# A change to a kernel

A Trainium2 kernel in raw Bass. Each change is traced through the code before it is run; then its result is given, and at the end why.

## The inputs

From the reference program:

~~~python
kernel_name = 'mk_seq_preln_d1_jaxref_r4_f8d974'
~~~

The reference program's inputs, by name, type and shape:

~~~text
L0_attn_x: float32 [4, 1024, 256]
L0_attn_ln_g: float32 [256]
L0_attn_ln_b: float32 [256]
L0_attn_Wq: float32 [256, 1024]
L0_attn_Wk: float32 [256, 1024]
L0_attn_Wv: float32 [256, 1024]
L0_attn_Wo: float32 [1024, 256]
L0_ffn_w1: float32 [1024, 256]
L0_ffn_b1: float32 [1024]
L0_ffn_w2: float32 [256, 1024]
L0_ffn_b2: float32 [256]
~~~

## The kernel

This version passes the check below. Parts that the changes do not touch are left out, as marked.

~~~python
from contextlib import ExitStack
import concourse.bass as bass
from concourse import mybir
P = 128
ALU = mybir.AluOpType
ACT = mybir.ActivationFunctionType
AX = mybir.AxisListType
F32 = mybir.dt.float32
F16 = mybir.dt.float16
BATCH, SEQ, DM = 4, 1024, 256
HEADS, HD, RANK = 16, 64, 8
CHUNK = P
CPB = SEQ // CHUNK
NCH = BATCH * CPB
PAIRS = HEADS // 2
QUADS = 4
KT = DM // P
HALF = HD // 2
FF = 1024
FT = FF // P
BANK = 512
NBANKS = 8
RIDGE, LN_EPS, SCALE, DECAY = 1e-4, 1e-5, 0.125, 0.9
GROUPS = (1, 1) + (2,) * 15
FIRST = tuple(sum(GROUPS[:g]) for g in range(len(GROUPS)))
TURNS = tuple(range(NCH))
BANKS = dict(T=1, KL=1, LG=1, KT=1, KA=1, KB=1, VA=1, VB=1, G=2, FT=2, FB=1, QT=1, SP=1, SX=1, SV=2, S=1, U=2, W=2, Y=2, YT=1, Z=1, ZT=1, BQ=1, BO=1,
             NB=1, AU=1, AT=1, Y3=1, HID=2, OUT=1)
PE_WEIGHT = dict(T=.31, KL=1.72, LG=.55, KT=1.72, KA=1.72, KB=1.72, VA=1.72, VB=1.72, G=1.9, FT=.93, FB=.45, QT=1.25, SP=1.25, SX=1.3, SV=1.46, S=.75, U=1.1,
                 W=1.1, Y=.8, YT=.45, Z=.75, ZT=.5, BQ=1.87, BO=1.87, NB=.57, AU=.95, AT=.95, Y3=.35, HID=1.87, OUT=1.85)
ACT_WEIGHT = dict(T=.95, KL=.65, LG=.35, KC=.65, KT=.65, KA=.65, KB=.65, VA=.65, VB=.65, G=1.35, FT=1.1, FB=.4, QT=.65, SP=.65, SX=2.4, SV=.95, S=.45, U=2.1,
                  W=1.2, Y=.9, YT=1.0, Z=.45, ZT=.55, BQ=.65, BO=.65, NB=.45, Y3=.45, GE0=2.2, GE1=2.2)
DVE_WEIGHT = dict(AU=.75, AT=1.4, X3=.45, Y3=.5, OUT=.95)
POOL_WEIGHT = dict(LO0=1.25, LO1=1.25)
SMALL = ("SP", "SX", "SV", "S", "U", "W", "Y", "YT", "Z", "ZT", "NB", "Y3")
FFN_PIECES = 11
QUERIES_FROM = 16
EARLY = 0
LN_WEIGHT = 1.75
MIX_FROM = 22
ALONE = 2.2
TURNS_AFTER = (5, 6, 7, 8)
LOAD = dict(LC=7.5, LS=7.5, LU=6.0, LF=5.0)
DVE_BEHIND = 1.2
def pivot_weight(t):
    return .65 + .00204 * HALF * (HALF - 1 - t)
def plan():
    order, where, before = [], {}, {}
    held = [None] * NBANKS
    taken = [0] * NBANKS
    free = [0.0] * NBANKS
    now = dict(pe=0.0, act=0.0, dve=5.0, pool=5.0)
    at = {}
    staged, sweep_order, pivots = [], [], {}
    waiting = [(0, b) for b in range(BATCH)]
    open_at = {}
    small_at, spread_at, mask_at, small_done = {}, {}, {}, {}
    norms = list(range(len(GROUPS)))
    latest = [""]
    def advance_dve():
        while True:
            while norms and now["dve"] <= now["pe"] + 4.0:
                g = norms[0]
                behind = FIRST[g] < sum(1 for c in range(NCH) if ("T", c) in where) + 4
                if staged and staged[0][1] <= now["dve"] + 1.0 and not behind:
                    break
                norms.pop(0)
                order.append(("LN", g))
                now["dve"] = max(now["dve"], now["pe"] - 2.0) + LN_WEIGHT * GROUPS[g] + .6
                for c in range(FIRST[g], FIRST[g] + GROUPS[g]):
                    at["LN", c] = now["dve"]
            for b, t in list(small_at.items()):
                if t <= now["pe"]:
                    del small_at[b]
                    order.append(("SML", b))
                    order.append(("MSTORE", b))
                    now["dve"] = max(now["dve"], t) + 8.0
                    spread_at[b] = now["dve"] + 3.0
            for b, t in list(spread_at.items()):
                if t <= now["pe"]:
                    del spread_at[b]
                    order.append(("MI", b))
                    mask_at[b] = now["pe"] + 4.0
            for b, t in list(mask_at.items()):
                if t <= now["pe"]:
                    del mask_at[b]
                    order.append(("MB", b))
                    small_done[b] = now["pe"] + 3.0
            ripe = [s for s in waiting if open_at.get(s, 1e9) <= now["pe"]]
            if ripe and len(staged) < 2:
                s = min(ripe, key=lambda s: s[1] + 1.5 * s[0])
                waiting.remove(s)
                sweep_order.append(s)
                j = len(sweep_order) - 1
                order.append(("SLOAD", j))
                staged.append((j, now["pe"] + 10.5))
                pivots[j] = 0
            if not staged:
                now["dve"] = max(now["dve"], now["pe"])
                return
            j, loaded = staged[0]
            start = max(now["dve"], loaded)
            if start > now["pe"] + DVE_BEHIND:
                return
            t = pivots[j]
            order.append(("PIV", (j, t)))
            now["dve"] = start + pivot_weight(t)
            pivots[j] += 1
            if pivots[j] == HALF:
                now["dve"] += .6
                order.append(("SSTORE", j))
                staged.pop(0)
                which, b = sweep_order[j]
                at["swept", which, b] = now["dve"] + 6.0
                if which == 0:
                    waiting.append((1, b))
    def follows(step, c):
        return dict(T=[("LN", c)], KL=[("T", c)], LG=[("KL", c)], KT=[("T", c)], KA=[("T", c)], KB=[("T", c)], VA=[("T", c)], VB=[("T", c)], G=[("VB", c)], SP=[("LC", c)], SX=[("SP", c)],
                    SV=[("SX", c)], S=[("LS", c)], U=[("S", c)], W=[("U", c // 2), ("LU", c // 2)] if step == "W" else [],
                    Y=[("W", 2 * c + 1)] if step == "Y" else [], YT=[("Y", c)], Z=[("YT", c)], BQ=[("YT", c)], ZT=[("Z", c)], BO=[("ZT", c)],
                    NB=[("LF", c), ("small", TURNS[c] // CPB)] if step == "NB" else [],
                    AU=[("NB", c)], AT=[("AU", c)], Y3=[("X3", c)], HID=[("Y3", c)], OUT=[("LO1", c)]).get(step, [])
    def frees(step, c):
        return dict(LC=[("SP", c - 1), ("SV", c - 2)], SP=[("SX", c - 2)], SX=[("SV", c - 1)], LS=[("U", c - 1)], LU=[("W", 2 * c - 1)],
                    S=[("U", c - 1)], U=[("W", 2 * c - 1)], W=[("Z", c // 2 - 1)], Y=[("YT", c - 1)], YT=[("BQ", c - 1)], Z=[("ZT", c - 1)], ZT=[("BO", c - 1)],
                    NB=[("AU", c - 2)]).get(step, [])
    def ready(step, c):
        return max([0.0] + [at.get(e, 1e9) for e in follows(step, c)] + [0.0 if e in where or e[1] < 0 else 1e9 for e in frees(step, c)])
    def bank(n):
        def key(k):
            t = max(free[k:k + n])
            beside = max(free[k ^ 1], now["pe"]) if n == 1 else 0.0
            return max(t, now["pe"]), -beside, k
        return min(range(0, NBANKS, n), key=key)
    def can_start(step, c):
        n = BANKS[step]
        k = bank(n)
        return max([now["pe"], ready(step, c)] + free[k:k + n])
    def put(step, c):
        order.append((step, c))
        if step in BANKS:
            n = BANKS[step]
            k = bank(n)
            now["pe"] = can_start(step, c) + PE_WEIGHT[step] * (ALONE if step in SMALL and latest[0] in SMALL else 1)
            latest[0] = step
            before[step, c] = [u for i, u in enumerate(held[k:k + n]) if u and u not in held[k:k + i]]
            where[step, c] = (k, taken[k])
            taken[k] += 1
            held[k:k + n] = [(step, c)] * n
            if step in ACT_WEIGHT:
                now["act"] = max(now["act"], now["pe"] + .15) + ACT_WEIGHT[step]
                end = now["act"] + .15
                if step in DVE_WEIGHT:
                    now["dve"] = max(now["dve"], end) + DVE_WEIGHT[step]
                    end = now["dve"] + .15
            elif step == "HID":
                end = 1e9
            else:
                now["dve"] = max(now["dve"], now["pe"] + .15) + DVE_WEIGHT[step]
                end = now["dve"] + .15
            at[step, c] = end
            free[k:k + n] = [end] * n
        elif step in ACT_WEIGHT:
            now["act"] = max(now["act"], now["pe"]) + ACT_WEIGHT[step]
            at[step, c] = now["act"] + .1
            if step == "GE1":
                k = where["HID", c][0]
                free[k:k + 2] = [now["act"] + .2] * 2
        elif step == "X3":
            now["dve"] = max(now["dve"], at["AT", c] + 1.5) + DVE_WEIGHT[step]
            at[step, c] = now["dve"] + .1
        elif step in POOL_WEIGHT:
            now["pool"] = max(now["pool"], at["GE" + step[-1], c]) + POOL_WEIGHT[step]
            at[step, c] = now["pool"] + .1
        elif step in LOAD:
            at[step, c] = now["pe"] + LOAD[step]
        if step == "SV" and c % half_batch == half_batch - 1:
            open_at[1, c // half_batch] = at["SV", c] + .5
        elif step == "LG" and c % CPB == CPB - 1:
            open_at[0, c // CPB] = at["LG", c] + .5
        elif step == "G" and c % CPB == CPB - 1 and c >= EARLY:
            open_at[0, c // CPB] = at["G", c] + .5
        elif step == "BO" and c % half_batch == half_batch - 1:
            order.append(("MLOAD", c // half_batch))
            small_at[c // half_batch] = at["Z", c] + 7.0
        advance_dve()
        for b in small_done:
            at["small", b] = small_done[b]
    half_batch = CPB // 2
    turns = len(TURNS)
    extra = [("FA", n) for n in range(FFN_PIECES)] + [("FT", n) for n in range(4)] + [("FB", 0)]
    turned = [("QT", n) for n in range(4)]
    main = [] if EARLY else [("T", 0)]
    for c in range(NCH):
        if c < EARLY and c % CPB == 0:
            main += [("T", c), ("KL", c)]
            for n in range(c + 1, c + CPB):
                main += [("T", n), ("KL", n), ("LG", n - 1)]
            main.append(("LG", c + CPB - 1))
        for step in ("KC", "KT", "VA", "VB", "T", "G") if c < EARLY else ("KA", "KB", "VA", "VB", "T", "G"):
            if step != "T" or EARLY <= c + 1 < NCH:
                main.append((step, c + (step == "T")))
            if c and extra:
                main.append(extra.pop(0))
            if c >= QUERIES_FROM and turned and step == "VA":
                main.append(turned.pop(0))
    def every(*steps, part=slice(None)):
        return [(step, e) for e in range(NCH // 2)[part] for step in steps]
    schur = [every("LC", "SP", "SX", "SV", part=slice(n, None, 2)) for n in range(2)]
    loads = [every("LS"), every("LU")]
    lead = [(step, 2 * e + n) if step == "W" else (step, e) for e in range(NCH // 2) for step, n in (("S", 0), ("U", 0), ("W", 0), ("W", 1))]
    tail = every("Y", "YT", "Z", "BQ", "ZT", "BO")
    turn = []
    for r in range(-4, turns + 3):
        for step, n in (("LF", r + 4), ("LO1", r - 1), ("AT", r + 1), ("LR", r + 3), ("OUT", r - 2), ("X3", r + 1), ("NB", r + 2),
                        ("HID", r), ("GE0", r), ("AU", r + 2), ("LO0", r), ("Y3", r + 1), ("GE1", r)):
            if 0 <= n < turns:
                turn.append((step, n))
    def settle(stream):
        while stream and stream[0][0] not in BANKS:
            step, c = stream[0]
            if step in ("LC", "LS", "LU"):
                if at.get(("swept", 0 if step == "LC" else 1, c // half_batch), 1e9) > now["pe"]:
                    return
                if ready(step, c) > now["pe"]:
                    return
            elif step == "LF" and ("BO", TURNS[c] // 2) not in where:
                return
            put(*stream.pop(0))
    streams = loads + schur + [main, tail, lead, turn]
    mixed = loads + schur + [tail, lead, main, turn]
    def pause():
        now["pe"] += .25
        advance_dve()
        for b in small_done:
            at["small", b] = small_done[b]
    while any(streams):
        for stream in streams:
            settle(stream)
        mix = not main or main[0][1] >= MIX_FROM
        able = [stream for stream in (mixed if mix else streams) if stream and stream[0][0] in BANKS
                and can_start(*stream[0]) <= now["pe"] + .25]
        if turn in able and turn[0][0] == "NB" and sum(("swept", w, b) in at for w in range(2) for b in range(BATCH)
                                                                         ) < TURNS_AFTER[TURNS[turn[0][1]] // CPB]:
            able.remove(turn)
        if not able:
            pause()
            continue
        large = [stream for stream in able if stream[0][0] not in SMALL]
        stream = large[0] if latest[0] in SMALL and large else able[0]
        put(*stream.pop(0))
    return order, sweep_order, where, before
ORDER, SWEEPS, WHERE, BEFORE = plan()
def build(nc, x, ln_g, ln_b, Wq, Wk, Wv, Wo, w1, b1, w2, b2, out):
    x_chunks = x.rearrange("b s d -> (b s) d").rearrange("(c p) d -> p c d", p=P)
    out_chunks = out.rearrange("b s d -> (b s) d").rearrange("(c p) d -> c p d", p=P)
    def scratch(name, shape):
        return nc.dram_tensor(name, shape, F32, kind="Internal").ap()
    res_d = scratch("res_d", [NCH, P, DM])
    gc_d = scratch("gc_d", [P, NCH, PAIRS, 3 * HALF])
    lead_in_d = scratch("lead_in_d", [NCH, HEADS, HALF, HALF])
    lead_d = scratch("lead_d", [BATCH, P, HALF, HD])
    comp_d = scratch("comp_d", [BATCH, P, HALF, HD])
    r_d = scratch("r_d", [NCH, P, PAIRS, HALF])
    sv_d = scratch("sv_d", [NCH, P, PAIRS // 2, 3 * HALF])
    f_d = scratch("f_d", [NCH, P, 2 * DM])
    m_d = scratch("m_d", [NCH, P, HALF])
    minv_d = scratch("minv_d", [BATCH, P, RANK, RANK])
    with ExitStack() as ctx:
        def sb(name, shape, dt=F32):
            return ctx.enter_context(nc.sbuf_tensor(name, shape, dt))
        def sem(name):
            return ctx.enter_context(nc.semaphore(name))
        psum = ctx.enter_context(nc.psum_tensor("psum", [P, NBANKS * BANK], F32))
        wkv = sb("wkv", [P, 2, KT, HEADS * HD])
        wqt = sb("wqt", [P, PAIRS, DM])
        wo = sb("wo", [P, PAIRS, DM])
        s1t = sb("s1t", [P, KT, FF], F16)
        s2t = sb("s2t", [P, FT, DM], F16)
        ident = sb("ident", [P, P])
        ident16 = sb("ident16", [P, P], F16)
        ones = sb("ones", [P, P])
        gain = sb("gain", [P, KT])
        bias = sb("bias", [P, KT])
        b1c = sb("b1c", [P, FT])
        b2r = sb("b2r", [P, DM])
        alpha1 = sb("alpha1", [P, FT])
        alpha2 = sb("alpha2", [P, KT])
        alpha2r = sb("alpha2r", [P, DM])
        half_neg = sb("half_neg", [P, 4])
        xhat = sb("xhat", [P, NCH, DM])
        xnt = xhat[:].rearrange("p c (t r) -> p c t r", r=P)
        stats = sb("stats", [P, 4, 6])
        mv = sb("mv", [P, 4, 2])
        spread = sb("spread", [P, 2, 4])
        rstd = sb("rstd", [P, 2, 4])
        work = sb("work", [P, 2, HALF, HD])
        outer = sb("outer", [P, (HALF - 1) * HALF])
        rd = sb("rd", [P, HALF])
        kv = sb("kv", [P, 2, HEADS * HD])
        gc = sb("gc", [P, 2, PAIRS, 3 * HALF])
        gl = sb("gl", [P, 2, PAIRS, HALF])
        gl0 = kv[:, 0].rearrange("p (c n) -> p c n", n=P)
        schur_mem = sb("schur_mem", [P, 4 * PAIRS * 3 * HALF + 2 * PAIRS * HD])
        gct = schur_mem[:, 0:4 * PAIRS * 3 * HALF].rearrange("p (e c h n) -> p e c h n", e=2, c=2, h=PAIRS)
        lp = schur_mem[:, 4 * PAIRS * 3 * HALF:].rearrange("p (c h n) -> p c h n", c=2, h=PAIRS)
        w1n = schur_mem[:, 0:FT * DM].rearrange("p (t d) -> p t d", d=DM)
        w2n = schur_mem[:, FT * DM:FT * DM + KT * FF].rearrange("p (t h) -> p t h", h=FF)
        pt = sb("pt", [P, 2, 2, PAIRS, HALF])
        xg = pt[:].rearrange("p e c h n -> p (e c h n)").rearrange("p (a k d) -> p a k d", a=2, k=2)
        lt = sb("lt", [P, 2, PAIRS, HALF])
        sv = sb("sv", [P, 2, PAIRS // 2, 3 * HALF])
        lps = sb("lps", [P, 2, PAIRS // 2, HD])
        vv = sb("vv", [P, 2, PAIRS // 2, HD])
        rr = sb("rr", [P, 2, PAIRS, HD])
        cu = sb("cu", [P, 2, 2, PAIRS // 2, HD])
        st = sb("st", [P, 2, PAIRS // 2, HALF])
        wmem = sb("wmem", [P, 2 * PAIRS * (2 * HD + HALF)])
        w = wmem[:, 0:2 * PAIRS * (HD + HALF)].rearrange("p (c k n) -> p c k n", c=2, n=HD + HALF)
        wt = wmem[:, 2 * PAIRS * (HD + HALF):].rearrange("p (c k n) -> p c k n", c=2, n=HD)
        wq = wmem[:, 0:KT * HEADS * HD].rearrange("p (t h) -> p t h", t=KT)
        absw = cu[:].rearrange("p u c s n -> p (u c s n)")
        zm = sb("zm", [P, 2, HD + HALF])
        zt = sb("zt", [P, 2 * QUADS * 2 * HALF])
        thin = sb("thin", [P, 2, 4 * HD])
        late = sb("late", [P, CPB * BANK])
        keys = late[:].rearrange("p (c n) -> p c n", n=BANK)
        fac = late[:, 0:4 * DM].rearrange("p (c n) -> p c n", n=2 * DM)
        msw = sb("msw", [P, RANK, 2 * RANK])
        mouter = sb("mouter", [P, (RANK - 1) * RANK])
        mrd = sb("mrd", [P, RANK])
        mprod = outer[:, 0:RANK ** 3].rearrange("p (a b c) -> p a b c", a=RANK, b=RANK)
        minv = sb("minv", [P, RANK, RANK])
        mi = sb("mi", [P, 2, CPB, RANK])
        own = sb("own", [P, QUADS])
        mblock = sb("mblock", [P, 2, CPB, HALF])
        fl = late[:, 4 * DM:10 * DM].rearrange("p (a n) -> p a n", n=2 * DM)
        nb = late[:, 10 * DM:12 * DM].rearrange("p (a n) -> p a n", n=DM)
        state = sb("state", [P, 2, KT * DM])
        lng = state[:].rearrange("p a (k d) -> p a k d", k=2)
        resl = sb("resl", [P, 2, DM])
        ht = late[:, 12 * DM:16 * DM]
        x2, x3 = (sb(name, [P, DM])[:] for name in ("x2", "x3"))
        x2b = sb("x2b", [P, 4, DM])
        diag = x2b[:, 0].rearrange("p (t n) -> p t n", n=P)
        st3 = sb("st3", [P, 6])
        mv3 = sb("mv3", [P, 2])
        ve3 = sb("ve3", [P, 1])
        rs3 = sb("rs3", [P, 1])
        y3t = sb("y3t", [P, 2, KT, P], F16)
        hsplit = sb("hsplit", [P, 2, 2, FT, P], F16)
        yo = sb("yo", [P, 2, DM])
        filled = [sem(f"filled{k}") for k in range(NBANKS)]
        drained = [sem(f"drained{k}") for k in range(NBANKS)]
        consts_loaded = sem("consts_loaded")
        qkv_loaded = [sem(f"qkv_loaded{n}") for n in range(3)]
        wo_loaded = sem("wo_loaded")
        ffw_loaded = sem("ffw_loaded")
        b1_loaded = sem("b1_loaded")
        b2_loaded = sem("b2_loaded")
        eye_ready, consts_ready, cleared = sem("eye_ready"), sem("consts_ready"), sem("cleared")
        eyes_placed = sem("eyes_placed")
        abs_done, sign_done, alpha_done, diag_done = sem("abs_done"), sem("sign_done"), sem("alpha_done"), sem("diag_done")
        eye16_done = sem("eye16_done")
        x_loaded = [sem(f"x_loaded{n}") for n in range(2)]
        ln_step, spread_ready, rstd_ready = sem("ln_step"), sem("spread_ready"), sem("rstd_ready")
        hat_done, res_ready = sem("hat_done"), sem("res_ready")
        res_stored = [sem(f"res_stored{n}") for n in range(2)]
        gc_stored = [sem(f"gc_stored{n}") for n in range(2)]
        lead_in_stored = [sem(f"lead_in_stored{n}") for n in range(2)]
        keys_placed = sem("keys_placed")
        work_cleared = sem("work_cleared")
        sweep_loaded = [sem(f"sweep_loaded{j}") for j in range(len(SWEEPS))]
        swept, inverted = sem("swept"), sem("inverted")
        sweep_stored = [sem(f"sweep_stored{j}") for j in range(len(SWEEPS))]
        schur_loaded = [sem(f"schur_loaded{n}") for n in range(2)]
        r_stored = [sem(f"r_stored{n}") for n in range(2)]
        sv_stored = sem("sv_stored")
        solve_loaded, sides_loaded = sem("solve_loaded"), sem("sides_loaded")
        f_stored = sem("f_stored")
        ms_stored = sem("ms_stored")
        own_ready, m_blocked = sem("own_ready"), sem("m_blocked")
        m_cleared, m_loaded, m_step, m_inverted = sem("m_cleared"), sem("m_loaded"), sem("m_step"), sem("m_inverted")
        minv_stored = sem("minv_stored")
        mi_loaded = [sem(f"mi_loaded{b}") for b in range(BATCH)]
        fac_loaded = [sem(f"fac_loaded{n}") for n in range(3)]
        res_loaded = [sem(f"res_loaded{n}") for n in range(2)]
        state_done = sem("state_done")
        x2_done, x2b_done, ln3_step = sem("x2_done"), sem("x2b_done"), sem("ln3_step")
        ve3_ready, rs3_ready, x3_ready = sem("ve3_ready"), sem("rs3_ready"), sem("x3_ready")
        y3_high = sem("y3_high")
        gelu_done, high_done, low_done = sem("gelu_done"), sem("high_done"), sem("low_done")
        scaled, o_done = sem("scaled"), sem("o_done")
        out_stored = [sem(f"out_stored{n}") for n in range(2)]
        block = ctx.enter_context(nc.Block())
        def wait(eng, s, value):
            if value > 0:
                eng.wait_ge(s, value)
        def is_filled(step, c):
            k, n = WHERE[step, c]
            return filled[k], n + 1
        def is_drained(step, c):
            k, n = WHERE[step, c]
            return drained[k], n + 1
        def place(step, c):
            k = WHERE[step, c][0]
            return psum[:, BANK * k:BANK * (k + BANKS[step])]
        def fill(step, c):
            return filled[WHERE[step, c][0]]
        def drain(step, c):
            return drained[WHERE[step, c][0]]
        def pieces(t, width):
            return t.rearrange("p (h n) -> p h n", n=width)
        def rows(q):
            return slice(HALF * q, HALF * (q + 1))
        def side(a):
            return slice(HD * a, HD * (a + 1))
        def y2(c, q, n):
            return w[:, c, QUADS * n + q, HD:]
        def z_columns(c, q, n):
            at = HALF * (2 * (QUADS * c + q) + n)
            return zt[:, at:at + HALF]
        HALF_BATCH = CPB // 2
        J = {s: j for j, s in enumerate(SWEEPS)}
        SWEEP_DMAS = (1, 4)
        PIV = 3
        PER_SWEEP = 1 + PIV * (HALF - 1) + 1
        @block.sync
        def _(sp):
# ... lines 430 to 489 left out
            def load_factors(r):
                c = TURNS[r]
                sp.wait_ge(f_stored, 16 * (c // 2 + 1))
                if r >= 3:
                    sp.wait_ge(*is_filled("AU", r - 3))
                sp.dma_start(fl[:, r % 3], f_d[c]).then_inc(fac_loaded[r % 3], 16)
            def load_residual(r):
                if r == 0:
                    for m in range(2):
                        sp.wait_ge(res_stored[m], 16 * len(GROUPS[m::2]))
                if r >= 2:
                    sp.wait_ge(*is_drained("AT", r - 2))
                sp.dma_start(resl[:, r % 2], res_d[TURNS[r]]).then_inc(res_loaded[r % 2], 16)
            for step, c in ORDER:
# ... lines 504 to 530 left out
                elif step == "BO":
                    sp.wait_ge(*is_drained("BQ", c))
                    sp.wait_ge(*is_drained("BO", c))
                    sp.dma_start(f_d[2 * c:2 * c + 2].rearrange("c p n -> p c n"), fac[:]).then_inc(f_stored, 16)
                elif step == "LF":
                    load_factors(c)
                elif step == "LR":
                    load_residual(c)
                elif step == "MI":
# ... lines 540 to 543 left out
                    for q in range(QUADS):
                        for u in range(QUADS):
                            at = HALF * q + RANK * u
                            sp.dma_start(mi[at:at + RANK, c % 2], src[q, u]).then_inc(mi_loaded[c], 16)
                elif step == "OUT":
                    sp.wait_ge(o_done, c + 1)
                    sp.dma_start(out_chunks[TURNS[c]], yo[:, c % 2]).then_inc(out_stored[c % 2], 16)
# ... lines 551 to 553 left out
        def _(pool):
            def load_x(g):
                pool.dma_start(xg[:, g % 2, 0:GROUPS[g]], x_chunks[:, FIRST[g]:FIRST[g] + GROUPS[g]]
                               ).then_inc(x_loaded[g % 2], 16)
# ... lines 558 to 607 left out
            def store_sweep(j):
                which, b = SWEEPS[j]
                pool.wait_ge(inverted, j + 1)
                pool.dma_start((lead_d, comp_d)[which][b], work[:, j % 2]).then_inc(sweep_stored[j], 16)
            def load_small(b):
                if b:
                    pool.wait_ge(m_inverted, b)
                nc.gpsimd.memset(msw[:, :, RANK:], 0.0).then_inc(m_cleared, 1)
                pool.wait_ge(m_cleared, 2 * b + 1)
                flat = msw[:].rearrange("p i n -> p (i n)")
                nc.gpsimd.memset(flat[:, RANK::2 * RANK + 1], 1.0).then_inc(m_cleared, 1)
                pool.wait_ge(ms_stored, 16 * HALF_BATCH * (b + 1))
                src = m_d[CPB * b:CPB * (b + 1)].rearrange("c (q u i) n -> u (c q) i n", q=QUADS, u=QUADS)
                for u in range(QUADS):
                    pool.dma_start(msw[rows(u), :, 0:RANK], src[u][:, :, RANK * u:RANK * (u + 1)]).then_inc(m_loaded, 16)
            def store_small(b):
                pool.wait_ge(m_inverted, b + 1)
                pool.dma_start(minv_d[b], minv[:]).then_inc(minv_stored, 16)
            def block_small(b):
                if b == 0:
                    pool.wait_ge(own_ready, 1)
                pool.wait_ge(mi_loaded[b], 256)
                if b >= 2:
                    pool.wait_ge(*is_filled("NB", CPB * (b - 1) - 1))
                for u in range(QUADS):
                    nc.gpsimd.tensor_scalar(mblock[:, b % 2, :, RANK * u:RANK * (u + 1)], mi[:, b % 2], own[:, u:u + 1], None, ALU.mult
                                            ).then_inc(m_blocked, 1)
            def biased(r):
                if r == 0:
                    pool.wait_ge(b2_loaded, 16)
                    pool.wait_ge(*is_filled("FB", 0))
                pool.wait_ge(*is_drained("AT", r))
                wait(pool, o_done, r - 3)
                nc.gpsimd.tensor_tensor(x2b[:, r % 4], x2, b2r[:], ALU.add).then_inc(x2b_done, 1)
            def low(r, n):
                if n == 0:
                    pool.wait_ge(high_done, r + 1)
                else:
                    pool.wait_ge(*is_drained("HID", r))
                t = slice(4 * n, 4 * n + 4)
                nc.gpsimd.tensor_tensor(hsplit[:, r % 2, 1, t].rearrange("p t r -> p (t r)"), ht[:, BANK * n:BANK * (n + 1)],
                                        hsplit[:, r % 2, 0, t].rearrange("p t r -> p (t r)"), ALU.subtract
                                        ).then_inc(low_done, 1)
            for step, c in ORDER:
                if step == "LN":
                    norm(c)
                elif step == "QT" and c == 3:
                    pool.wait_ge(*is_filled("QT", 3))
                    nc.gpsimd.memset(w[:, :, :, HD:], 0.0).then_inc(cleared, 1)
# ... lines 657 to 664 left out
                elif step == "MB":
                    block_small(c)
                elif step == "AT":
                    pool.wait_ge(ve3_ready, c + 1)
                    nc.gpsimd.tensor_tensor(rs3[:], ve3[:], half_neg[:, 0:1], ALU.pow).then_inc(rs3_ready, 1)
                    biased(c)
                elif step == "LO0":
                    low(c, 0)
                elif step == "LO1":
                    low(c, 1)
        @block.scalar
        def _(act):
            def query_weights(n):
                act.wait_ge(*is_filled("QT", n))
                nc.scalar.mul(wqt[:, 2 * n:2 * n + 2].rearrange("p h d -> p (h d)"), place("QT", n), SCALE
                              ).then_inc(drain("QT", n), 1)
            def place_eyes():
                act.wait_ge(eye_ready, 2)
                act.wait_ge(cleared, 2)
                for a in range(2):
                    sl = rows(2 * a + 1)
                    eye = ident[sl, sl].unsqueeze(1).broadcast_to([HALF, 2 * PAIRS, HALF])
                    nc.scalar.copy(rr[sl, :, :, HALF:].rearrange("p a h n -> p (a h) n"), eye).then_inc(eyes_placed, 1)
                    nc.scalar.copy(lt[sl].rearrange("p a h n -> p (a h) n"), eye).then_inc(eyes_placed, 1)
# ... lines 689 to 712 left out
            def normalized(c):
                if c == 0:
                    act.wait_ge(consts_loaded, 32)
                act.wait_ge(*is_filled("T", c))
                for t in range(KT):
                    ins = nc.scalar.activation(xnt[:, c, t], place("T", c)[:, P * t:P * (t + 1)], ACT.Identity,
                                               scale=gain[:, t:t + 1], bias=bias[:, t:t + 1])
                ins.then_inc(drain("T", c), 1)
            def early_keys(c):
                act.wait_ge(*is_filled("KL", c))
                if c >= CPB:
                    act.wait_ge(keys_placed, c - CPB + 1)
                    act.wait_ge(*is_filled("LG", c - CPB))
                nc.scalar.copy(keys[:, c % CPB], place("KL", c)).then_inc(drain("KL", c), 1)
            def early_gram(c):
                act.wait_ge(*is_filled("LG", c))
                if c >= CPB:
                    act.wait_ge(*is_filled("G", CPB - 1))
                nc.scalar.copy(gl0[:, c % CPB], place("LG", c)[:, 0:P]).then_inc(drain("LG", c), 1)
            def by_halves(c):
                return kv[:, 0].rearrange("p (h u e) -> p h u e", u=2, e=HALF)
            def place_keys(c):
                if c % CPB == 0:
                    for n in range(2):
                        act.wait_ge(lead_in_stored[n], 16 * (c + CPB) // 2)
                else:
                    act.wait_ge(*is_filled("G", c - 1))
                act.wait_ge(*is_drained("KL", c))
                nc.scalar.copy(by_halves(c)[:, :, 0], pieces(keys[:, c % CPB], HALF)).then_inc(keys_placed, 1)
            def late_keys(c):
                act.wait_ge(*is_filled("KT", c))
                nc.scalar.copy(by_halves(c)[:, :, 1], pieces(place("KT", c), HALF)).then_inc(drain("KT", c), 1)
            def projected(step, c, n, half):
                act.wait_ge(*is_filled(step, c))
                if c:
                    act.wait_ge(*is_filled("G", c - 1))
                nc.scalar.copy(kv[:, n, BANK * half:BANK * (half + 1)], place(step, c)).then_inc(drain(step, c), 1)
            def gram(c):
                act.wait_ge(*is_filled("G", c))
                wait(act, gc_stored[c % 2], 16 * (c // 2))
                src = pieces(place("G", c), P)
                if c >= EARLY:
                    wait(act, lead_in_stored[c % 2], 16 * EARLY // 2 + 32 * ((c - EARLY) // 2))
                    nc.scalar.copy(gl[:, c % 2], src[:, :, 0:HALF])
                nc.scalar.copy(gc[:, c % 2], src[:, :, HALF:]).then_inc(drain("G", c), 1)
            def signs(n):
                act.wait_ge(*is_filled("FT", n))
                if n < 2:
                    dst = s1t[:, n]
                else:
                    dst = s2t[:, 4 * (n - 2):4 * (n - 1)].rearrange("p t d -> p (t d)")
                nc.scalar.copy(dst, place("FT", n)).then_inc(drain("FT", n), 1)
            def leading_inverse(e):
                act.wait_ge(*is_filled("SP", e))
                if e < 2:
                    act.wait_ge(res_ready, len(GROUPS))
                wait(act, r_stored[e % 2], 16 * (e // 2))
                nc.scalar.copy(pt[:, e % 2].rearrange("p c h n -> p (c h n)"), place("SP", e)).then_inc(drain("SP", e), 1)
            def crosses(e):
                act.wait_ge(*is_filled("SX", e))
                if e:
                    act.wait_ge(*is_filled("SV", e - 1))
                src = place("SX", e)
                for a in range(2):
                    nc.scalar.mul(lt[rows(2 * a)].rearrange("p c h n -> p (c h n)"), src[rows(2 * a)], -1.0)
                for a in range(2):
                    ins = nc.scalar.mul(pt[rows(2 * a + 1), e % 2].rearrange("p c h n -> p (c h n)"), src[rows(2 * a + 1)], -1.0)
                ins.then_inc(drain("SX", e), 1)
            def complements(e):
                act.wait_ge(*is_filled("SV", e))
                wait(act, sv_stored, 16 * e)
                nc.scalar.copy(sv[:].rearrange("p c s n -> p c (s n)"), pieces(place("SV", e), BANK)[:, :, 0:12 * HALF]
                               ).then_inc(drain("SV", e), 1)
            def comp_inverse(e):
                act.wait_ge(*is_filled("S", e))
                if e:
                    act.wait_ge(*is_filled("U", e - 1))
                nc.scalar.copy(st[:].rearrange("p c s n -> p (c s n)"), place("S", e)[:, 0:8 * HALF]
                               ).then_inc(drain("S", e), 1)
            def lower_rows(e):
                act.wait_ge(*is_filled("U", e))
                if e:
                    act.wait_ge(*is_filled("W", 2 * e - 1))
                for a in range(2):
                    sl = rows(2 * a + 1)
                    ins = nc.scalar.copy(cu[sl].rearrange("p u c s n -> p (u c s n)"), place("U", e)[sl])
                ins.then_inc(drain("U", e), 1)
            def solved(c):
                act.wait_ge(*is_filled("W", c))
                if c >= 2:
                    act.wait_ge(*is_filled("Z", c // 2 - 1))
                src = place("W", c).rearrange("p (n t q e) -> p n t q e", n=2, t=2, q=QUADS)
                nc.scalar.copy(w[:, c % 2, :, 0:HD].rearrange("p (n q) e -> p n q e", n=2), src[:, :, 0])
                nc.scalar.copy(wt[:, c % 2].rearrange("p (n q) e -> p n q e", n=2), src[:, :, 1]).then_inc(drain("W", c), 1)
# ... lines 807 to 817 left out
            def basis(e):
                act.wait_ge(*is_filled("YT", e))
                if e:
                    act.wait_ge(*is_filled("BQ", e - 1))
                src = place("YT", e).rearrange("p (c n q r) -> p c n q r", c=2, n=2, q=QUADS)[:, :, :, :, 0:RANK]
                for a in range(2):
                    for n in range(2):
                        at = HD + RANK * (2 * n + a)
                        ins = nc.scalar.copy(w[side(a), :, QUADS * n:QUADS * (n + 1), at:at + RANK], src[side(a), :, n])
                ins.then_inc(drain("YT", e), 1)
            def products(e):
                act.wait_ge(*is_filled("Z", e))
                wait(act, ms_stored, 16 * e)
                if e:
                    act.wait_ge(*is_filled("ZT", e - 1))
                nc.scalar.copy(zm[:].rearrange("p c n -> p (c n)"), place("Z", e)[:, 0:2 * (HD + HALF)]).then_inc(drain("Z", e), 1)
            def product_columns(e):
                act.wait_ge(*is_filled("ZT", e))
                if e:
                    act.wait_ge(*is_filled("BO", e - 1))
                src = place("ZT", e)[:, 0:2 * P].rearrange("p (k n a r) -> p k n a r", n=2, a=2, r=RANK)
                dst = zt[:].rearrange("p (k g r) -> p k g r", g=2 * QUADS, r=RANK)
                for a in range(2):
                    ins = nc.scalar.copy(dst[side(a), :, a::6], src[side(a), :, :, a])
                ins.then_inc(drain("ZT", e), 1)
            def factors(step, e, n):
                act.wait_ge(*is_filled(step, e))
                wait(act, f_stored, 16 * e)
                nc.scalar.copy(fac[:, :, DM * n:DM * (n + 1)], pieces(place(step, e), DM)).then_inc(drain(step, e), 1)
            def applied(r):
                act.wait_ge(*is_filled("NB", r))
                if r >= 2:
                    act.wait_ge(*is_filled("AU", r - 2))
                nc.scalar.copy(nb[:, r % 2], place("NB", r)[:, 0:DM]).then_inc(drain("NB", r), 1)
            def turned(r):
                act.wait_ge(*is_filled("Y3", r))
                if r:
                    act.wait_ge(*is_filled("HID", r - 1))
                nc.scalar.copy(y3t[:, 0].rearrange("p t r -> p (t r)"), place("Y3", r)[:, 0:DM]).then_inc(y3_high, 1)
            def gelu(r, n):
                if r == 0 and n == 0:
                    act.wait_ge(b1_loaded, 16)
                if n == 0:
                    act.wait_ge(*is_filled("HID", r))
                wait(act, low_done, 2 * (r - 1) + n + 1)
                for t in range(4 * n, 4 * n + 4):
                    nc.scalar.activation(ht[:, P * t:P * (t + 1)], place("HID", r)[:, P * t:P * (t + 1)], ACT.Gelu,
                                         scale=alpha1[:, t:t + 1], bias=b1c[:, t:t + 1]).then_inc(gelu_done, 1)
                if r >= 2:
                    act.wait_ge(*is_filled("OUT", r - 2))
                act.wait_ge(gelu_done, FT * r + 4 * n + 4)
                nc.scalar.copy(hsplit[:, r % 2, 0, 4 * n:4 * n + 4].rearrange("p t r -> p (t r)"),
                               ht[:, BANK * n:BANK * (n + 1)]).then_inc(drain("HID", r) if n else high_done, 1)
            for step, c in ORDER:
                if step == "T":
# ... lines 873 to 923 left out
                elif step == "BO":
                    factors("BO", c, 1)
                elif step == "NB":
                    applied(c)
                elif step == "Y3":
                    turned(c)
                elif step == "GE0":
                    gelu(c, 0)
                elif step == "GE1":
                    gelu(c, 1)
        @block.vector
        def _(dve):
            V = nc.vector
            step_of, pivots_made, inverses_made = [0], [0], [0]
            def link(ins):
                step_of[0] += 1
                ins.then_inc(ln_step, 1)
            def settle():
                dve.wait_ge(ln_step, step_of[0])
            def place_own():
                dve.wait_ge(eye_ready, 2)
                V.tensor_reduce(own[:], ident[:].rearrange("p (q u i) -> p u q i", q=QUADS, u=QUADS), AX.XY, ALU.add
                                ).then_inc(own_ready, 1)
# ... lines 947 to 1039 left out
            def decay(r):
                dve.wait_ge(*is_filled("AU", r))
                src, new, old = place("AU", r), state[:, r % 2], state[:, (r - 1) % 2]
                if r >= 2:
                    dve.wait_ge(*is_filled("AT", r - 2))
                else:
                    for n in range(2):
                        dve.wait_ge(res_stored[n], 16 * len(GROUPS[n::2]))
                if TURNS[r] % CPB == 0:
                    V.tensor_copy(new, src).then_inc(drain("AU", r), 1)
                else:
                    dve.wait_ge(*is_drained("AU", r - 1))
                    V.scalar_tensor_tensor(out=new, in0=old, scalar=DECAY, in1=src, op0=ALU.mult, op1=ALU.add
                                           ).then_inc(drain("AU", r), 1)
            def attention_out(r):
                if r == 0:
                    dve.wait_ge(*is_drained("FB", 0))
                dve.wait_ge(*is_filled("AT", r))
                dve.wait_ge(res_loaded[r % 2], 16 * (r // 2 + 1))
                wait(dve, x2b_done, r)
                V.tensor_tensor(x2, place("AT", r)[:, 0:DM], resl[:, r % 2], ALU.add).then_inc(drain("AT", r), 1)
                dve.wait_ge(*is_drained("AT", r))
                V.bn_stats(st3[:], x2).then_inc(ln3_step, 1)
                dve.wait_ge(ln3_step, 2 * r + 1)
# ... lines 1064 to 1066 left out
            def third_norm(r):
                dve.wait_ge(rs3_ready, r + 1)
                if r:
                    dve.wait_ge(*is_filled("Y3", r - 1))
                V.tensor_scalar(x3, x2, mv3[:, 0:1], rs3[:], ALU.subtract, ALU.mult).then_inc(x3_ready, 1)
            def turned(r):
                dve.wait_ge(y3_high, r + 1)
                if r:
                    dve.wait_ge(*is_filled("HID", r - 1))
                V.tensor_tensor(y3t[:, 1].rearrange("p t r -> p (t r)"), place("Y3", r)[:, 0:DM],
                                y3t[:, 0].rearrange("p t r -> p (t r)"), ALU.subtract).then_inc(drain("Y3", r), 1)
            def finish(r):
                dve.wait_ge(*is_filled("OUT", r))
                wait(dve, out_stored[r % 2], 16 * (r // 2))
                V.tensor_tensor(yo[:, r % 2], place("OUT", r)[:, 0:DM], alpha2r[:], ALU.mult).then_inc(drain("OUT", r), 1)
                dve.wait_ge(*is_drained("OUT", r))
                dve.wait_ge(x2b_done, r + 1)
                V.tensor_tensor(yo[:, r % 2], yo[:, r % 2], x2b[:, r % 4], ALU.add).then_inc(o_done, 1)
            for step, c in ORDER:
# ... lines 1086 to 1089 left out
                elif step == "SML":
                    small(c)
                elif step == "AU":
                    decay(c)
                elif step == "AT":
                    attention_out(c)
                elif step == "X3":
                    third_norm(c)
                elif step == "Y3":
                    turned(c)
                elif step == "OUT":
                    finish(c)
        @block.tensor
        def _(pe):
            mm = nc.tensor.matmul
            def begin(step, c):
                for held, e in BEFORE[step, c]:
                    pe.wait_ge(*is_drained(held, e))
                return place(step, c)
            def transpose_input(c):
                if c == 0:
                    pe.wait_ge(eye_ready, 2)
                dst = begin("T", c)
                pe.wait_ge(hat_done, c + 1)
                for t in range(KT):
                    ins = nc.tensor.transpose(dst[:, P * t:P * (t + 1)], xhat[:, c, P * t:P * (t + 1)], ident[:])
                ins.then_inc(fill("T", c), 1)
            def project(step, c, n, half):
                if c == 0:
                    pe.wait_ge(qkv_loaded[n], 16)
                dst = begin(step, c)
                pe.wait_ge(*is_drained("T", c))
                for t in range(KT):
                    ins = mm(dst[:], xnt[:, c, t], wkv[:, n, t, BANK * half:BANK * (half + 1)], start=t == 0, stop=t == KT - 1)
                ins.then_inc(fill(step, c), 1)
            def turn_query_weights(n):
                if n == 0:
                    pe.wait_ge(qkv_loaded[2], 16)
                dst = begin("QT", n)
                for t in range(KT):
                    nc.tensor.transpose(dst[:, P * t:P * (t + 1)], wq[:, t, 2 * P * n:2 * P * n + P], ident[:])
                    for a in range(2):
                        at, cols = DM + P * t, side(4 * n + 3 - a)
                        ins = mm(dst[side(a), at:at + P], wq[:, t, cols], ident[:], start=True, stop=True)
                ins.then_inc(fill("QT", n), 1)
            def early_keys(step, c, half):
                if c == 0 and half == 0:
                    pe.wait_ge(qkv_loaded[0], 16)
                dst = begin(step, c)
                pe.wait_ge(*is_drained("T", c))
                for t in range(KT):
                    w = wkv[:, 0, t].rearrange("p (h u e) -> p h u e", u=2, e=HALF)[:, :, half]
                    ins = mm(dst[:], xnt[:, c, t], w, start=t == 0, stop=t == KT - 1)
                ins.then_inc(fill(step, c), 1)
            def early_gram(c):
                dst = begin("LG", c)
                pe.wait_ge(*is_drained("KL", c))
                for k in range(QUADS):
                    for q in range(QUADS):
                        k1 = keys[:, c % CPB, HALF * (QUADS * k + q):HALF * (QUADS * k + q + 1)]
                        ins = mm(dst[rows(q), HALF * k:HALF * (k + 1)], k1, k1, start=True, stop=True)
                ins.then_inc(fill("LG", c), 1)
# ... lines 1152 to 1176 left out
            def spread_alpha():
                dst = begin("FB", 0)
                pe.wait_ge(diag_done, 2)
                pe.wait_ge(consts_ready, 2)
                mm(dst[:, 0:DM], ones[:], x2b[:, 0], start=True, stop=True
                   ).then_inc(fill("FB", 0), 1)
            def leading_inverse(e):
                dst = begin("SP", e)
                pe.wait_ge(schur_loaded[e % 2], 64 * (e // 2 + 1))
                for c in range(2):
                    for h in range(PAIRS):
                        at = HALF * (PAIRS * c + h)
                        for a in range(2):
                            sl = rows(2 * a)
                            ins = mm(dst[sl, at:at + HALF], lp[sl, c, h, HALF:], lp[sl, c, h, 0:HALF], start=True, stop=True)
                ins.then_inc(fill("SP", e), 1)
# ... lines 1193 to 1217 left out
            def comp_inverse(e):
                dst = begin("S", e)
                pe.wait_ge(solve_loaded, 64 * (e + 1))
                for c in range(2):
                    for s in range(PAIRS // 2):
                        at = HALF * (PAIRS // 2 * c + s)
                        for q in range(QUADS):
                            sl = rows(q)
                            ins = mm(dst[sl, at:at + HALF], lps[sl, c, s, HALF:], lps[sl, c, s, 0:HALF], start=True, stop=True)
                ins.then_inc(fill("S", e), 1)
            def lower_rows(e):
                dst = begin("U", e)
                pe.wait_ge(*is_drained("S", e))
                for c in range(2):
                    for s in range(PAIRS // 2):
                        for q in range(QUADS):
                            at = BANK * (q % 2) + HD * (PAIRS // 2 * c + s)
                            ins = mm(dst[rows(q | 1), at:at + HD], st[rows(q), c, s], vv[rows(q), c, s], start=True, stop=True)
                ins.then_inc(fill("U", e), 1)
# ... lines 1237 to 1261 left out
            def basis(e):
                dst = begin("YT", e)
                pe.wait_ge(*is_drained("Y", e))
                for c in range(2):
                    for n in range(2):
                        at = P * (2 * c + n)
                        ins = nc.tensor.transpose(dst[:, at:at + P], thin[:, c, P * n:P * (n + 1)], ident[:])
                ins.then_inc(fill("YT", e), 1)
            def products(e):
                dst = begin("Z", e)
                pe.wait_ge(*is_drained("YT", e))
                for c in range(2):
                    for n in range(2):
                        for q in range(QUADS):
                            at = (HD + HALF) * c
                            ins = mm(dst[rows(q), at:at + HD + HALF], y2(c, q, n), w[:, c, QUADS * n + q], start=n == 0, stop=n == 1)
                ins.then_inc(fill("Z", e), 1)
            def product_columns(e):
                dst = begin("ZT", e)
                pe.wait_ge(*is_drained("Z", e))
                for c in range(2):
                    for a in range(2):
                        ins = mm(dst[side(a), P * c:P * (c + 1)], zm[:, c, 0:HD], ident[:], start=True, stop=True)
                ins.then_inc(fill("ZT", e), 1)
            def factors(step, e, thin_columns, weights):
                dst = begin(step, e)
                for c in range(2):
                    for n in range(2):
                        for q in range(QUADS):
                            ins = mm(dst[rows(q), DM * c:DM * (c + 1)], thin_columns(c, q, n), weights[:, 2 * q + n],
                                     start=n == 0, stop=n == 1)
                ins.then_inc(fill(step, e), 1)
            def query_factors(e):
                if e == 0:
                    for n in range(4):
                        pe.wait_ge(*is_drained("QT", n))
                pe.wait_ge(*is_drained("YT", e))
                factors("BQ", e, y2, wqt)
            def output_factors(e):
                if e == 0:
                    pe.wait_ge(wo_loaded, 64)
                pe.wait_ge(*is_drained("ZT", e))
                factors("BO", e, z_columns, wo)
            def apply_inverse(r):
                c = TURNS[r]
                b = c // CPB
                dst = begin("NB", r)
                pe.wait_ge(fac_loaded[r % 3], 16 * (r // 3 + 1))
                pe.wait_ge(m_blocked, QUADS * (b + 1))
                for q in range(QUADS):
                    ins = mm(dst[rows(q), 0:DM], mblock[rows(q), b % 2, c % CPB], fl[rows(q), r % 3, DM:], start=True, stop=True)
                ins.then_inc(fill("NB", r), 1)
            def operator(r):
                dst = begin("AU", r)
                pe.wait_ge(*is_drained("NB", r))
                for t in range(KT):
                    ins = mm(dst[:, DM * t:DM * (t + 1)], fl[:, r % 3, P * t:P * (t + 1)], nb[:, r % 2], start=True, stop=True)
                ins.then_inc(fill("AU", r), 1)
            def attend(r):
                dst = begin("AT", r)
                pe.wait_ge(*is_drained("AU", r))
                for t in range(KT):
                    ins = mm(dst[:, 0:DM], xnt[:, TURNS[r], t], state[:, r % 2, DM * t:DM * (t + 1)],
                             start=t == 0, stop=t == KT - 1)
                ins.then_inc(fill("AT", r), 1)
            def turn(r):
                dst = begin("Y3", r)
                pe.wait_ge(x3_ready, r + 1)
                for t in range(KT):
                    ins = nc.tensor.transpose(dst[:, P * t:P * (t + 1)], x3[:, P * t:P * (t + 1)], ident[:])
                ins.then_inc(fill("Y3", r), 1)
            def hidden(r):
                if r == 0:
                    for n in range(4):
                        pe.wait_ge(*is_drained("FT", n))
                dst = begin("HID", r)
                pe.wait_ge(*is_drained("Y3", r))
                for t in range(FT):
                    for k in range(KT):
                        for part in range(2):
                            ins = mm(dst[:, P * t:P * (t + 1)], s1t[:, k, P * t:P * (t + 1)], y3t[:, part, k],
                                     start=k + part == 0, stop=k + part == KT)
                ins.then_inc(fill("HID", r), 1)
            def output(r):
                dst = begin("OUT", r)
                for n in range(2):
                    pe.wait_ge(low_done, 2 * r + n + 1)
                    for t in range(4 * n, 4 * n + 4):
                        for part in range(2):
                            ins = mm(dst[:, 0:DM], hsplit[:, r % 2, part, t], s2t[:, t], start=t + part == 0,
                                     stop=t + part == FT)
                ins.then_inc(fill("OUT", r), 1)
            for step, c in ORDER:
                if step == "T":
# ... lines 1356 to 1400 left out
                elif step == "BO":
                    output_factors(c)
                elif step == "NB":
                    apply_inverse(c)
                elif step == "AU":
                    operator(c)
                elif step == "AT":
                    attend(c)
                elif step == "Y3":
                    turn(c)
                elif step == "HID":
                    hidden(c)
                elif step == "OUT":
                    output(c)
_INS = ["L0_attn_x", "L0_attn_ln_g", "L0_attn_ln_b", "L0_attn_Wq", "L0_attn_Wk", "L0_attn_Wv", "L0_attn_Wo",
        "L0_ffn_w1", "L0_ffn_b1", "L0_ffn_w2", "L0_ffn_b2"]
def kernel(**inputs):
# ... lines 1418 to 1423 left out
    for name in _INS:
        a = _np.ascontiguousarray(inputs[name])
        arrays[f"in_{name}_dram"] = a
        args.append(nc.dram_tensor(f"in_{name}_dram", a.shape, _mybir.dt.from_np(a.dtype), kind="ExternalInput").ap())
    args.append(nc.dram_tensor("out_0_dram", (BATCH, SEQ, DM), _mybir.dt.float32, kind="ExternalOutput").ap())
# ... lines 1429 to 1432 left out
~~~

## The check

Each version is built for the chip and then run in the instruction-level simulator with its race detector on. The run must end, and the outputs must be finite and agree with the reference within bounds. A version can fail by a data race, a semaphore race, a deadlock, NaN or inf, wrong values, a read of memory that it has not written, or a refusal by the build. The simulator fills memory that was never written with NaN and refuses most reads of bytes that still belong to an earlier tile.

## Change 1, to the kernel above

~~~diff
--- before.py
+++ after.py
@@ -30,7 +30,7 @@
                  W=1.1, Y=.8, YT=.45, Z=.75, ZT=.5, BQ=1.87, BO=1.87, NB=.57, AU=.95, AT=.95, Y3=.35, HID=1.87, OUT=1.85)
 ACT_WEIGHT = dict(T=.95, KL=.65, LG=.35, KC=.65, KT=.65, KA=.65, KB=.65, VA=.65, VB=.65, G=1.35, FT=1.1, FB=.4, QT=.65, SP=.65, SX=2.4, SV=.95, S=.45, U=2.1,
                   W=1.2, Y=.9, YT=1.0, Z=.45, ZT=.55, BQ=.65, BO=.65, NB=.45, Y3=.45, GE0=2.2, GE1=2.2)
-DVE_WEIGHT = dict(AU=.75, AT=1.4, X3=.45, Y3=.5, OUT=.95)
+DVE_WEIGHT = dict(AU=.75, AT=1.4, X3=.8, Y3=.5, OUT=1.45)
 POOL_WEIGHT = dict(LO0=1.25, LO1=1.25)
 SMALL = ("SP", "SX", "SV", "S", "U", "W", "Y", "YT", "Z", "ZT", "NB", "Y3")
 FFN_PIECES = 11
@@ -212,8 +212,8 @@
     tail = every("Y", "YT", "Z", "BQ", "ZT", "BO")
     turn = []
     for r in range(-4, turns + 3):
-        for step, n in (("LF", r + 4), ("LO1", r - 1), ("AT", r + 1), ("LR", r + 3), ("OUT", r - 2), ("X3", r + 1), ("NB", r + 2),
-                        ("HID", r), ("GE0", r), ("AU", r + 2), ("LO0", r), ("Y3", r + 1), ("GE1", r)):
+        for step, n in (("LF", r + 4), ("LO1", r - 1), ("AT", r + 1), ("LR", r + 3), ("OUT", r - 2), ("AU", r + 2), ("NB", r + 3),
+                        ("X3", r + 1), ("HID", r), ("Y3", r + 1), ("GE0", r), ("LO0", r), ("GE1", r)):
             if 0 <= n < turns:
                 turn.append((step, n))
     def settle(stream):
~~~

### Trace

1. Hunks.
   - Hunk 1: `X3` goes from .45 to .8 and `OUT` from .95 to 1.45 in `DVE_WEIGHT`. These feed only the clocks of `plan()`, and so `ORDER`, `SWEEPS`, `WHERE` and `BEFORE`.
   - Hunk 2: the `turn` tuple. `AU r+2` moves ahead of `X3 r+1`, `NB` goes from r+2 to r+3, and `Y3 r+1` moves ahead of `GE0 r`. This touches `fl`, `nb`, `state`, `x2`, `x3`, `y3t`, `ht`, `hsplit`, `mblock` and the banks of those steps.

2. Hunk 1. No engine code reads the weights. Can a changed bank plan leave a reuse unguarded? `before[step, c]` records every holder of the chosen banks, and `begin` waits on `is_drained` for each one. Counts come from `taken[k]`. Any plan that ends is therefore guarded bank by bank.

3. First trips of hunk 2.
   - r=-4: LF0.
   - r=-3: LF1, LR0, NB0.
   - r=-2: LF2, LR1, AU0, NB1.
   - r=-1: LF3, AT0, LR2, AU1, NB2, X3 0, Y3 0.
   - r=0: LF4, AT1, LR3, AU2, NB3, X3 1, HID0, Y3 1, GE0 0, LO0 0, GE1 0.

   The last OUT, number 31, comes at r=33, inside `range(-4, turns + 3)`. NB31 is at r=28, and no index is dropped.

4. `fl` has three slots; is NB one step too early for them? NB3 reads slot 0 after `fac_loaded[0]` reaches 32. LF3 is issued at r=-1 behind `sp.wait_ge(*is_filled("AU", r - 3))`, that is AU0, which was queued at r=-2. Slot 0's earlier readers, NB0 and AU0, are complete by then. Middle trip r=10: LF14 waits for AU11 (r=9), and NB13 reads what LF13 loaded at r=9. The increments on one `fac_loaded` are separated by the same AU wait, so no wait can be met by the wrong DMA.

5. `nb` has two slots. NB3 writes slot 1, last read by AU1; `applied` has `act.wait_ge(*is_filled("AU", r - 2))`, and AU1 is at r=-1. AU2 reads slot 0 at the same time. The planner's `NB=[("AU", c - 2)]` gives the same order, so NB can lead AU by one.

6. `state`: does AU2 overwrite what AT reads? `decay(2)` writes slot 0 behind `is_filled("AT", 0)`, and AT0 is at r=-1. AT1 reads slot 1, which `decay(2)` only reads. `decay(3)` writes slot 1 behind AT1. Closed.

7. DVE now runs AT r+1, OUT r-2, AU r+2, X3 r+1, Y3 r+1. X3 reads `x2` and `mv3`; AU touches neither. The next AT overwrites `x2`: X3 r raises `x3_ready`, PE's `turn(r)` waits for it, ACT raises `y3_high`, and DVE's `turned(r)` waits for that before AT r+1. The write is ordered by semaphores, not by queue order. Part of `attention_out` is left out (the `ve3` lines), but they keep their place within AT.

8. Y3 before GE0. ACT's `turned(r+1)` waits for `is_filled("HID", r)`; HID r stands just before Y3 r+1 in the list, so `y3t` is free and the wait points backward. The two readers of the Y3 bank are separated by `y3_high`. HID's bank pair keeps `end = 1e9` until GE1. Meanwhile only Y3, one bank, must be placed; X3 is already put, and six other banks exist. The planner cannot lock itself.

9. Remaining waits, all of which should point backward in `ORDER`.
   - `gelu(r, n)` wants LO0 r-1 or LO1 r-1 and OUT r-2: earlier.
   - `low(r, 1)` wants GE1 r, put one iteration before.
   - OUT r-2 wants `low_done` 2r-2, from LO1 r-2.
   - `biased(r+1)` wants `o_done` r-2, from OUT r-3.
   - AT r+1 wants AU r+1, from iteration r-1.
   - LR r+3 wants AT r+1, just put.

10. `mblock`: `block_small(2)` waits on `is_filled("NB", 7)` and `block_small(3)` on NB15. MB is emitted by time, so an MB2 before NB7 would block Pool and its LO steps. NB7 moves from r=5 to r=4, which helps. Batch 0's turns open at 5 sweeps, while MB2 needs sweep (1, 2), then the later solve steps and the small inversion. Each sweep weighs about 53 us for 32 pivots, against several us per turn, so the lead is wide; the exact plan cannot be fully run by hand. NB8 still needs `at["small", 1]`, set only after MB1 is in `ORDER`.

11. Does NB r+3 at a batch edge stall X3 and HID behind it for ever? The gate counts sweeps, which advance through `pause()`, and BO and SML sit in other streams. None waits on `turn`, apart from step 10's MB.

12. Weighing. No step found a forward wait or an uncovered reuse. The riskiest new access is NB r+3 writing `nb` one iteration sooner, closed by `act.wait_ge(*is_filled("AU", r - 2))`. The remaining doubt is a replanned order that puts MB ahead of its NB, a deadlock. The forecast is that the version passes.

Verdict before the run: it passes the check (chance of passing: 88 in 100).

### Result

The version deadlocked.

~~~text
DeadlockException: Deadlock detected!
simulate(): machine quiescent with 16 timeline(s) still parked — deadlock:
  Core 0: DVE waits for PL, PL waits for PE, PE waits for DVE.
  Core 0: DVE is stuck at I-6222 (EventSemaphore, just before kernel.py:1071): rs3_ready (Sem196) is 12 and must be >= 13. PL I-1325 (TensorTensor, kernel.py:669) would add 1, but comes 6 instructions after I-1316, where PL is stuck; 19 m
~~~

## Trying a fix

DVE sits in `third_norm(12)`, wanting `rs3_ready` 13. Pool's I-1325 is the `pow` of AT12. Six back is I-1316, where Pool is held by the wait of `block_small` on `is_filled("NB", CPB * (b - 1) - 1)`. NB7 is already behind PE, so this is MB3 waiting for NB15. PE reaches NB15 only at r=12, after Y3 12, which needs X3 12: the ring. PE's own line is cut off. Step 10 named this wait but trusted the lead it judged for MB2. `advance_dve` emits MB by time alone; the replanned turns of hunk 2, weighed by hunk 1, let MB3 precede AT12. The slot wait is needed, so the planner must hold MB until its NB is in `ORDER`.

~~~diff
--- before.py
+++ after.py
@@ -83,5 +83,5 @@
                     mask_at[b] = now["pe"] + 4.0
             for b, t in list(mask_at.items()):
-                if t <= now["pe"]:
+                if t <= now["pe"] and (b < 2 or ("NB", CPB * (b - 1) - 1) in where):
                     del mask_at[b]
                     order.append(("MB", b))
~~~

MB3 now follows NB15 in `ORDER`, and NB15 needs only MB1's `m_blocked` count of 8, so Pool's wait points backward. MB2 likewise follows NB7, and their order holds. Emitting MB moves no planner clock; only `small_done` shifts, and NB24 comes nine turns after NB15. `pause()` keeps retrying a held MB. The risks are a left-out wait around MI and a second fault that the early stop hid; both look small. Chance of passing: 88 in 100.

The patched version passed the check.

The run confirms the cure: the emission condition enforces MB3 behind NB15, keeps both hunks and adds no wait; MB2 and MB3 give up possible early placement. The forecast's "NB15 needs only MB1's `m_blocked` count" holds among the MB steps alone: NB15 also waits on `fac_loaded` and on the bank drains that `begin` takes from `BEFORE`. The message does not print the semaphore of I-1316; MB3 is read from the count of six instructions, and the patch, which changes only when MB is emitted, bears that out. The patched version was not run on a chip, and neither hunk alone. `load_small`'s `m_inverted` wait appears to rest likewise on SML's emission time; the body of `small` and the branch that calls `load_small` are left out.

## Why change 1 failed

The deciding rule comes from the code: each engine runs its waits in `ORDER`, so a wait that points forward there closes a ring when the step it wants stands, in some engine's queue, behind one that needs the waiting engine's later work. Waits that all point backward exclude such a ring. The wait in `block_small` is itself needed, since `mblock[:, b % 2]` is reused two batches later.

Before the change that order rested on the plan's timing alone. No run separates the two hunks. A chip would hang as well, because these are real semaphore waits in each engine's queue.

The trace in hindsight. Step 10 met the danger and argued it away. Its "so the lead is wide" compared batch 0's turns with MB2 and never did the sum for MB3 against NB15. The 53 us per sweep is right (20.8 + 32.4), but turns also lose time to the other streams, since `turn` is last in both `streams` and `mixed`. A gate that lets turns start at 5 or 6 sweeps does not say when NB15 is put.

`mask_at` tested only `now["pe"]`, and no entry of `follows` or `frees` names MB; stepping the printed `plan()` would have shown MB3's place. Step 12 kept that order as its "remaining doubt", yet ranked the `nb` write as the riskiest access, and its "No step found a forward wait" left the edge unproved. Step 2's bank argument covers data reuse, not cycles in program order. Step 11's "BO and SML sit in other streams" is wrong for SML, which is in no stream: `advance_dve` emits it by time, as it does MB. The checks of `fl`, `nb`, `state` and `x2` in steps 4 to 7 hold. The patched version supplies the missing edge, and its run showed no second fault.

To carry over. When a change shifts planner weights or step order, check every wait in the engine code, for each batch separately, against an enforced edge in the planner or against the `ORDER` that the planner really gives; a lead roughly estimated in time replaces neither.
